# A change to a kernel

A Trainium2 kernel in Tile. Each change is traced through the code before it is run; then its result is given, and at the end why.

## The inputs

The reference program's inputs, by name, type and shape:

~~~text
x: float32 [6250, 256]
src: int32 [100000]
dst: int32 [100000]
L0_gnn_W: float32 [256, 256]
L0_mix_w_qkv: float32 [768, 256, 5]
L0_mix_bn_gamma: float32 [768]
L0_mix_bn_beta: float32 [768]
L0_mix_w_dw: float32 [768, 1, 5]
L0_mix_w_pw: float32 [768, 32, 1]
L0_mix_w_res: float32 [256, 512, 1]
L0_mix_b_res: float32 [256]
L0_ffn_W_gat: float32 [256, 16]
L0_ffn_att_src: float32 [4, 4]
L0_ffn_att_dst: float32 [4, 4]
L0_ffn_b_gat: float32 [16]
L0_ffn_ln_gamma: float32 [16]
L0_ffn_ln_beta: float32 [16]
L0_ffn_W1: float32 [4, 256, 512]
L0_ffn_b1: float32 [4, 512]
L0_ffn_W2: float32 [4, 512, 256]
L0_ffn_b2: float32 [4, 256]
L0_ffn_edge_index: int32 [2, 131072]
L1_gnn_W: float32 [2, 256, 256]
L1_gnn_b: float32 [2, 256]
L1_gnn_resW: float32 [256, 256]
L1_gnn_resb: float32 [256]
L1_mix_w_qkv: float32 [1536, 256]
L1_mix_w_out: float32 [256, 512]
L1_mix_b_out: float32 [256]
L1_ffn_gamma: float32 [256]
L1_ffn_beta: float32 [256]
L1_ffn_Wr: float32 [256, 8]
L1_ffn_br: float32 [8]
L1_ffn_W1: float32 [8, 256, 512]
L1_ffn_b1: float32 [8, 512]
L1_ffn_W2: float32 [8, 512, 256]
L1_ffn_b2: float32 [8, 256]
~~~

## The kernel

This version passes the check below. Parts that the changes do not touch are left out, as marked.

~~~python
import math
from contextlib import ExitStack, nullcontext
from types import SimpleNamespace
import concourse.bass as bass
import concourse.tile as tile
from concourse import mybir
from concourse._compat import with_exitstack
F32 = mybir.dt.float32
F32R = mybir.dt.float32r
BF16 = mybir.dt.bfloat16
I32 = mybir.dt.int32
U16 = mybir.dt.uint16
AF = mybir.ActivationFunctionType
ALU = mybir.AluOpType
AX = mybir.AxisListType
# ... lines 16 to 18 left out
PSUM = bass.MemoryType.PSUM
DRAM = bass.MemoryType.DRAM
P = 128
N = 6250
D = 256
NG = 49
NPAD = NG * P
LAST = N - (NG - 1) * P
NB = NG + 1
# ... lines 28 to 30 left out
ATANH_MAX = 0.5 * math.log((1.0 + MAXN32) / (1.0 - MAXN32))
# ... lines 32 to 38 stand in the diff
def chunks(total, size):
    return [(i, min(size, total - i)) for i in range(0, total, size)]
class Env:
    def __init__(self, ctx, tc):
        self.ctx, self.tc, self.nc = ctx, tc, tc.nc
        self.cp = ctx.enter_context(tc.tile_pool(name="consts", bufs=1))
        self.big = ctx.enter_context(tc.tile_pool(name="big", bufs=1))
        self.sp = ctx.enter_context(tc.tile_pool(name="small", bufs=2))
        self.dp = ctx.enter_context(tc.tile_pool(name="dram", bufs=1, space=DRAM))
        nc, cp = self.nc, self.cp
        self.iota = cp.tile([P, P], F32, name="iota")
        nc.gpsimd.iota(self.iota, pattern=[[1, P]], base=0, channel_multiplier=0,
                       allow_small_or_imprecise_dtypes=True)
        part = cp.tile([P, 1], F32, name="part")
        nc.gpsimd.iota(part, pattern=[[0, 1]], base=0, channel_multiplier=1,
                       allow_small_or_imprecise_dtypes=True)
        self.part = part
        self.ident = cp.tile([P, P], F32, name="ident")
        nc.vector.tensor_scalar(self.ident, self.iota, part, None, op0=ALU.is_equal)
        self.step = cp.tile([P, P], F32, name="step")
        nc.vector.tensor_scalar(self.step, self.iota, -1.0, part, op0=ALU.add, op1=ALU.is_equal)
        nc.vector.tensor_tensor(self.step, self.ident, self.step, op=ALU.subtract)
        nc.vector.tensor_scalar(self.step[:, :1], part, P - 1.0, None, op0=ALU.is_equal)
        nc.vector.tensor_scalar(self.step[:1, :1], self.step[:1, :1], 1.0, None, op0=ALU.add)
        nc.vector.tensor_scalar(self.step, self.step, 0.5, None, op0=ALU.mult)
# ... lines 64 to 66 left out
        nc.vector.tensor_scalar(self.valid, part, float(LAST), None, op0=ALU.is_lt)
# ... lines 68 to 79 left out
        shape = list(like.shape)
# ... lines 81 to 97 left out
        self.tc.keep_in_program_order(self.nc.scalar.preload_act_table_set("natural_log_exp_and_others"))
    def clip_factor(self, out, ss):
        self.rsqrt(out, ss, floor=1e-18, log=True)
        self.nc.vector.tensor_scalar(out, out, ATANH_MAX, 1.0, op0=ALU.mult, op1=ALU.min)
    def stats(self, mv, x):
        st = self.sp.tile([P, 6], F32, tag="bn6", bufs=4, name="bn6")
        self.nc.vector.bn_stats(st, x)
        self.nc.vector.bn_aggr(mv, st)
    def transpose2(self, out, x, pp, tag="tp", dve=False):
        nc = self.nc
        ps = pp.tile([P, 4, P], F32, tag=tag, bufs=2, name="tp")[:, :2]
# ... lines 109 to 133 left out
class Bitonic:
    def __init__(self, e, X, pp, F, streams):
        self.e, self.nc, self.X, self.pp, self.F, self.streams = e, e.nc, X, pp, F, streams
        self.cur = {s: 0 for s in streams}
        self.levels = (F * P - 1).bit_length()
        self.hold = {}
# ... lines 140 to 145 left out
        self.cur[s] = 1 - c
# ... lines 147 to 160 left out
        c, F = k - 7, self.F
# ... lines 162 to 170 left out
        for b0, n in chunks(s[1] - s[0], 4):
            ps = self.pp.tile([P, 512], F32, tag="srt", bufs=2, name="srt_ps")
# ... lines 173 to 180 left out
        self.hold[s] = r
# ... lines 182 to 185 left out
        for ps, b0, n in self.hold[s]:
# ... lines 187 to 193 left out
        D, nb = d // P, self.F // P
        at = {b0 + i: ps[:, i * P : (i + 1) * P] for s in self.streams for ps, b0, n in self.hold[s] for i in range(n)}
# ... lines 196 to 203 left out
    def wide(self, d):
        for s in self.streams:
            a, o = self.swap(s)
        F = self.F
        at = F // (2 * d) * 2 * d
# ... lines 209 to 212 left out
        if at < F:
            m = max(0, F - at - d)
            if m:
# ... lines 216 to 222 stand in the diff
            w += [lambda k=k, c=c, s=s: self.stage(s, 1 << c, k) for k in range(1, 7) for c in range(k - 1, -1, -1)]
            w += stages(s, 6) + [lambda s=s: self.turn(s, 8)]
        for k in range(8, self.levels + 1):
            top = k - 8
# ... lines 227 to 244 stand in the diff
        self.T = self.C + NG * run
        assert self.C % max(run, 1) == 0
        self.F = -(-self.T // P) * P
        nb = self.F // P
        self.streams = [(0, (nb + 1) // 2), ((nb + 1) // 2, nb)]
    def space(self, wp):
        self.X = [wp.tile([P, self.F], F32, name=f"{self.name}_X{i}") for i in range(2)]
    def load_edges(self, t, ap, fill, most):
        nc, C = self.e.nc, self.C
# ... lines 254 to 261 left out
    def prepare(self, wp, key_ap, other_ap, n_act=0):
        e, C, nc = self.e, self.C, self.e.nc
        X = self.X
# ... lines 265 to 280 left out
        nc, C = self.e.nc, self.C
        n_act = n_act // 8 * 8 if n_act < C else C
# ... lines 283 to 286 left out
    def count(self, wp, pp, deg, n_act=0):
        e, C, nc = self.e, self.C, self.e.nc
        n_act = n_act // 8 * 8 if n_act < C else C
        ps = [pp.tile([P, NG], F32, tag="srt", bufs=2, name=f"deg_ps{i}") if m else None
              for i, m in enumerate((n_act, C - n_act))]
# ... lines 292 to 297 left out
            og = wp.tile([P, NG, 8], BF16, tag="og", bufs=2, name="og")
# ... lines 299 to 304 left out
                        ol = wp.tile([P, 4, P], BF16, tag="ola", bufs=2, name="ol")
# ... lines 306 to 308 left out
                ol = wp.tile([P, P, 8], BF16, tag="s_t", bufs=2, name="ol")
# ... lines 310 to 320 left out
                d = pp.tile([P, NG], F32, tag="srt", bufs=2, name="runs_ps")
# ... lines 322 to 329 left out
        at = len(more) / (len(w) + 1)
        mixed, j = [], 0
# ... lines 332 to 343 left out
    def pads(self, wp, pp, deg):
        e, C, T, F, nc = self.e, self.C, self.T, self.F, self.e.nc
        X = self.X[0].bitcast(I32)
        ps = pp.tile([P, NG], F32, tag="srt", bufs=2, name="cnt_ps")
        nc.tensor.matmul(ps, e.ones, deg, start=True, stop=True)
        need_i = wp.tile([P, NG], I32, tag="need_i", name="need_i")
        nc.vector.tensor_scalar(need_i, ps, -1.0, None, op0=ALU.mult)
        nc.vector.tensor_scalar(need_i, need_i, self.run * P - 1, None, op0=ALU.bitwise_and)
        need = wp.tile([P, 2, NG], F32, tag="need", name="need")
        nc.vector.tensor_copy(need[:, 0], need_i)
        for r in range(self.run):
            nc.vector.tensor_scalar(need[:, 1], need[:, 0], -float(r * P), e.part, op0=ALU.add, op1=ALU.is_gt)
            at = wp.tile([P, NG], F32, tag="pad_at", name="pad_at")
            nc.vector.tensor_scalar(at, e.iota[:, :NG], 256.0, -256.0 * NG, op0=ALU.mult, op1=ALU.add)
            nc.vector.tensor_tensor(at, at, need[:, 1], op=ALU.mult)
# ... lines 359 to 366 left out
        nc, C = self.e.nc, self.C
# ... lines 368 to 372 left out
    def mark(self):
        X = self.X[0].bitcast(I32)
# ... lines 375 to 381 stand in the diff
        w += [(lambda i=i: count[i](), 2.0) for i in range(-(-self.C // 8) + 1)]
        if self.run:
            return w + [lambda: self.pads(wp, pp, deg)] + self.sort(pp) + [lambda: self.finish(wp)]
# ... lines 385 to 398 stand in the diff
        self.gidx, self.dl = K, other[:, :T]
        self.gts = wp.tile([1, T], I32, tag=f"{self.name}_lg", name=f"{self.name}_gts")
        nc.vector.tensor_scalar(self.gts, K[:1], 21, 63, op0=ALU.logical_shift_right, op1=ALU.bitwise_and)
        nc.vector.tensor_scalar(dl, K, 13, 255, op0=ALU.logical_shift_right, op1=ALU.bitwise_and)
        nc.vector.tensor_copy(self.dl, dl)
        nc.vector.tensor_scalar(K, K, 8191, None, op0=ALU.bitwise_and)
    def save_rows(self):
        X = self.X[self.net.cur[self.streams[0]]].bitcast(I32)
        self.rows = self.e.dp.tile([1, 1 + self.F * P + 1024], I32, name=f"{self.name}_rows")
        o = self.rows[0, 1 : 1 + self.F * P]
        self.e.nc.sync.dma_start(o.rearrange("(b q j) -> q b j", q=P, j=P), X.rearrange("q (b j) -> q b j", j=P))
    def groups(self, t, engines=(DVE,)):
        n = min(REGS, self.T - t)
        _, regs = self.e.nc.values_load_multi_w_load_instructions(
            self.gts[0:1, t : t + n], engines=list(engines), min_val=0, max_val=NG,
            skip_runtime_bounds_check_because="groups are below 49, or 49 for tiles that are none")
# ... lines 415 to 421 left out
class Tiles:
    run = 1
    def __init__(self, e, wp, kept, kept_g, name, t0, T):
        self.e, self.T = e, T
        t = wp.tile([P, 2, T], F32, name=f"{name}_kept")
        e.nc.sync.dma_start(t, kept[:, :, t0 : t0 + T])
        self.gidx, self.dl = t[:, 0].bitcast(I32), t[:, 1]
        self.gts = wp.tile([1, T], I32, name=f"{name}_gts")
        e.nc.sync.dma_start(self.gts, kept_g[:, t0 : t0 + T])
# ... lines 431 to 437 stand in the diff
    def __init__(self, e, name, n_edges):
        super().__init__(e, name, n_edges)
        self.bins = NG - self.LOW, NG * self.LOW
        self.T = self.C + self.bins[0]
        self.F = -(-(self.C + sum(self.bins)) // P) * P
        self.low0 = self.F - self.C - self.bins[1]
        self.trash = ((self.bins[0] << 21) | (128 << 13) | N)
        cp, dp = e.cp, e.dp
# ... lines 446 to 449 left out
        self.kept_l = dp.tile([P, 2, self.F - self.low0], BF16, name=f"{name}_kept_l")
        self.kept_s = dp.tile([P, self.F - self.low0], F32, name=f"{name}_kept_s")
    def temp(self, wp, shape, dt=I32):
        return wp.tile(shape, dt, tag="s_t", bufs=2, name="s_t")
    def prepare(self, wp, key_ap, other_ap, n_act=0):
        nc, C = self.e.nc, self.C
        key, code = (self.X[i].bitcast(I32)[:, :C] for i in (1, 0))
        t0, t1 = (self.temp(wp, [P, self.F - self.low0])[:, :C] for _ in range(2))
# ... lines 458 to 463 left out
        nc.vector.scalar_tensor_tensor(code, key, 2.0, t0, op0=ALU.mult, op1=ALU.subtract)
# ... lines 465 to 469 left out
        nc.vector.tensor_scalar(t1, oth, 7, None, op0=ALU.arith_shift_right)
# ... lines 471 to 476 left out
        nc.vector.tensor_tensor(t1, t1, code, op=ALU.bitwise_xor)
        nc.vector.tensor_tensor(t1, t1, t0, op=ALU.bitwise_and)
        nc.vector.tensor_tensor(code, code, t1, op=ALU.bitwise_xor)
    def begin_pairs(self, pp):
        self.pairs_ps = pp.tile([self.LOW, NG], F32, tag="srt", bufs=2, name="pairs_ps")
        self.counted = 0
    def end_pairs(self, wp):
        self.pairs = wp.tile([self.LOW, NG], F32, name="pairs")
        self.e.nc.vector.tensor_copy(self.pairs, self.pairs_ps)
    def count_pairs(self, wp, iota8, og, c0, n):
        nc, C = self.e.nc, self.C
        o = wp.tile([P, NG, 8], BF16, tag="og2", bufs=2, name="og2")
# ... lines 489 to 494 left out
    def pads(self, wp, pp, deg):
        e, C, F, nc, L = self.e, self.C, self.F, self.e.nc, self.LOW
        H, B = self.bins[0], sum(self.bins)
        ps = pp.tile([P, 512], F32, tag="srt", bufs=2, name="cnt_ps")
        nc.tensor.matmul(ps[:, :NG], e.ones, deg, start=True, stop=True)
        ps2 = pp.tile([P, 512], F32, tag="srt", bufs=2, name="cnt2_ps")
        for g in range(L):
            sel = wp.tile([L, P], F32, tag="og2", bufs=2, name="pairs_sel")
# ... lines 503 to 505 left out
        ni = wp.tile([P, B], I32, tag="ola", bufs=2, name="bins_i")
# ... lines 507 to 527 left out
        for b0, w in chunks(self.bins[1], P):
# ... lines 529 to 531 left out
        X = self.X[0].bitcast(I32)
# ... lines 533 to 540 left out
        nc, T, low = self.e.nc, self.T, slice(self.low0, self.F)
        K, o = K.bitcast(I32), other.bitcast(I32)
        t0, t1 = (self.temp(wp, [P, self.F - self.low0]) for _ in range(2))
        nc.vector.tensor_scalar(o[:, low], K[:, low], 15, 4095, op0=ALU.logical_shift_right, op1=ALU.bitwise_and)
        same = t1.bitcast(F32)
# ... lines 546 to 554 left out
        K, o, dl = K[:, :T], o[:, :T], other[:, :T]
        nc.vector.tensor_scalar(o, K, 21, 63, op0=ALU.logical_shift_right, op1=ALU.bitwise_and)
        gts = wp.tile([1, T], I32, tag=f"{self.name}_lg", name=f"{self.name}_gts")
# ... lines 558 to 561 left out
        nc.vector.tensor_scalar(K, K, 8191, None, op0=ALU.bitwise_and)
        nc.vector.tensor_scalar(K, K, float(N), None, op0=ALU.min)
# ... lines 564 to 567 left out
        self.main = Tiles(self.e, wp, self.kept, self.kept_g, f"{self.name}_m", 0, self.HIGH_TILES)
    def rest(self, wp):
        return Tiles(self.e, wp, self.kept, self.kept_g, f"{self.name}_r", self.HIGH_TILES, self.T - self.HIGH_TILES)
    def more(self, i):
        return self.e.nc.values_load(self.n_tiles[:, i : i + 1], min_val=0, max_val=self.F,
                                     skip_runtime_bounds_check_because="the sort has as many tiles")
class Pairs:
    def __init__(self, srt):
        self.e, self.srt = srt.e, srt
        self.blocks = srt.e.dp.tile([(srt.F + 1) * P, P], F32, name="pair_blocks")
    def clear(self, wp):
        z = wp.tile([P, P], F32, name="pair_z")
        self.e.nc.vector.memset(z, 0.0)
# ... lines 581 to 607 stand in the diff
                nc.vector.scalar_tensor_tensor(o[:, i], prev[0], same[:, t + i : t + i + 1], s.ps[:, i],
# ... lines 609 to 616 left out
    def sums(self, wp, pp, tag, table, acc):
# ... lines 618 to 634 left out
        def end():
            for k in range(2):
# ... lines 637 to 639 left out
                for i in range(L):
# ... lines 641 to 647 stand in the diff
        self.work = [w if isinstance(w, tuple) else (w, 1.0) for w in work]
        self.per = sum(w for _, w in self.work) / max(steps, 1)
        self.goal = self.done = 0.0
        self.at = 0
    def step(self):
        self.goal += self.per
        while self.at < len(self.work) and self.done + self.work[self.at][1] / 2 <= self.goal + 1e-6:
            f, w = self.work[self.at]
            with self.tc.high_priority(offset=self.ahead) if self.ahead else nullcontext():
                f()
            self.done += w
            self.at += 1
    def finish(self):
        while self.at < len(self.work):
# ... lines 662 to 670 stand in the diff
    for t in range(srt.T):
        with e.tc.high_priority(offset=ahead):
# ... lines 673 to 700 left out
def layernorm_terms(e, name):
    mv = e.cp.tile([P, NG, 2], F32, tag="ln_mv", name=f"{name}_mv")
    rs = e.cp.tile([P, NG], F32, tag="ln_rs", name=f"{name}_rs")
    nb = e.cp.tile([P, NG], F32, tag="ln_nb", name=f"{name}_nb")
    return mv, rs, nb
def layernorm_finish(e, mv, rs, nb):
    e.rsqrt(rs, mv[:, :, 1], bias=EPS)
    e.nc.vector.scalar_tensor_tensor(nb, mv[:, :, 0], -1.0, rs, op0=ALU.mult, op1=ALU.mult)
# ... lines 709 to 920 left out
    def finish(self, c4):
        e, nc = self.e, self.e.nc
        rn = self.wp.tile([P, NG], F32, name="m_rn")
        e.rsqrt(rn, self.ss, floor=1e-30)
        nc.vector.tensor_tensor(c4, self.ss, rn, op=ALU.mult)
        nc.scalar.activation(c4, c4, AF.Tanh)
        nc.vector.tensor_scalar(c4, c4, MAXN, None, op0=ALU.min)
        nc.vector.tensor_tensor(c4, c4, rn, op=ALU.mult)
def layer0_first(e, a, srts, router, pairs):
# ... lines 930 to 936 left out
    table = e.dp.tile([NPAD, D], F32, name="table0")
    mv, rs, nb = layernorm_terms(e, "ln0")
    with e.tc.tile_pool(name="p0", bufs=1) as wp, e.tc.tile_pool(name="p0_ps", bufs=1, space=PSUM) as pp:
        e.signs = Signs(e, wp)
        f = wp.tile([P, NG], F32, name="log_f")
        tscale = wp.tile([P, NG], F32, name="tscale")
        s_src.space(wp)
        s_gat.space(wp)
        mix = Mix0(e, wp, pp, hT, a)
        with e.tc.tile_pool(name="p0a", bufs=1) as w0:
            s_src.prepare(w0, a["src"], a["dst"], s_src.C * 28 // 100)
            router.clear(w0)
            pairs.clear(w0)
            for g0, n in chunks(NG, 4):
                load_nodes(e, acc[:, g0 : g0 + n], a["x"], g0, n)
            nc.vector.memset(acc[:, NG], 0.0)
            w0T = w0.tile([P, 2, D], F32, name="w0")
            nc.sync.dma_start(w0T, a["g0_WT"].rearrange("(k p) o -> p k o", p=P))
            for g in range(NG):
                e.stats(mv[:, g], acc[:, g])
            layernorm_finish(e, mv, rs, nb)
            ss = w0.tile([P, NG], F32, name="xn_ss")
            nc.vector.tensor_tensor(ss, rs, rs, op=ALU.mult)
            nc.vector.scalar_tensor_tensor(ss, mv[:, :, 1], float(D), ss, op0=ALU.mult, op1=ALU.mult)
            logmap_factor(e, w0, f, ss)
            nc.vector.tensor_tensor(rs, rs, f, op=ALU.mult)
            nc.vector.tensor_tensor(nb, nb, f, op=ALU.mult)
            for w in s_src.count(w0, pp, deg_s, s_src.C * 28 // 100):
                w()
            s_src.pads(w0, pp, deg_s)
            nc.vector.tensor_scalar(deg_s, deg_s, 1.0, None, op0=ALU.add)
            e.rsqrt(deg_s, deg_s)
            nc.vector.tensor_scalar(f, f, 0.25, None, op0=ALU.max)
            nc.vector.reciprocal(f, f)
            nc.vector.tensor_tensor(tscale, deg_s, f, op=ALU.mult)
            e.log_table()
            net = Interleave(s_src.sort(pp), 4 * NG)
            for g in range(NG):
                nc.scalar.activation(acc[:, g], acc[:, g], AF.Identity, bias=nb[:, g : g + 1], scale=rs[:, g : g + 1])
                e.transpose2(hT[:, g], acc[:, g], pp, tag="agg")
                net.step()
# ... lines 978 to 987 stand in the diff
            net.finish()
            s_src.finish(wp)
        with e.tc.tile_pool(name="p1", bufs=1, reuse_waits="tile") as w1:
# ... lines 991 to 997 stand in the diff
                x = w1.tile([P, 4, D], F32, tag="m_vv", bufs=2, name="x_in")
                load_nodes(e, x[:, :n], a["x"], g0, n)
                for j in range(n):
                    nc.vector.scalar_tensor_tensor(ft[:, g0 + j], ft[:, g0 + j], c4[:, g0 + j : g0 + j + 1], x[:, j],
                                                   op0=ALU.mult, op1=ALU.add)
    return ft, acc, deg_s
def normalize(e, out, xs, g, rs, nb):
    e.nc.scalar.activation(out, xs[:, g], AF.Identity, bias=nb[:, g : g + 1], scale=rs[:, g : g + 1])
# ... lines 1006 to 1031 left out
class Router:
    CH = 80
    def __init__(self, e, srt):
        self.e, self.srt = e, srt
        self.slots = srt.F * P
        assert srt.n == self.slots
        dram = lambda shape, name: e.dp.tile(shape, F32, name=name)
        self.table = dram([NPAD, 20], "gat_table")
        self.target = dram([NPAD, 4], "gat_target")
        self.at_first = dram([self.slots + NPAD, 4], "gat_first")
        self.sums = dram([self.slots + 1, 24], "gat_sums")
        self.carried = dram([NPAD + 2 * P, 24], "gat_carried")
        self.writes = []
        self.first_i = e.cp.tile([P, NG], I32, name="gat_first_i")
        self.last_i = e.cp.tile([P, NG], I32, name="gat_last_i")
        self.used = e.cp.tile([1, 1], I32, name="gat_used")
    def clear(self, wp):
        nc = self.e.nc
        z = wp.tile([P, 512], F32, name="gat_z")
        nc.vector.memset(z, 0.0)
# ... lines 1052 to 1059 stand in the diff
        v = self.carried[:].rearrange("(p r) c -> p r c", p=P)
        nc.sync.dma_start(v, none[:, None, :].to_broadcast(list(v.shape)))
# ... lines 1062 to 1314 left out
class Experts:
# ... lines 1316 to 1328 left out
    def run(self, xs, yT, gates, g0, n):
# ... lines 1330 to 1340 left out
        for x in range(E + 1):
# ... lines 1342 to 1351 left out
            if prev is not None:
                for j in range(n):
                    ps = pp.tile([P, 512], F32, tag="o", bufs=3, name="o_ps")
                    for hb in range(4):
                        nc.tensor.matmul(ps[:, :D], prev[:, hb, j * P : (j + 1) * P], self.w2[:, 4 * (x - 1) + hb],
                                         start=(hb == 0), stop=(hb == 3))
                    nc.vector.scalar_tensor_tensor(xs[:, g0 + j], ps[:, :D], gates[:, j, x - 1 : x], xs[:, g0 + j],
                                                   op0=ALU.mult, op1=ALU.add)
            prev = hid
def layer_stats(e, xs, name):
    mv, rs, nb = layernorm_terms(e, name)
    for g in range(NG):
        e.stats(mv[:, g], xs[:, g])
    layernorm_finish(e, mv, rs, nb)
    return rs, nb
class Experts0:
    def __init__(self, e, wp, pp, yT, a):
        self.e, self.wp, self.pp, self.yT, self.a = e, wp, pp, yT, a
        nc = e.nc
        self.out = e.dp.tile([NPAD, 4 * D], F32, name="f0_out")
        self.b1 = wp.tile([P, 16], F32, name="f0_b1")
        nc.sync.dma_start(self.b1, a["f0_b1"])
        self.b2 = wp.tile([P, 4, D], F32, name="f0_b2")
        nc.sync.dma_start(self.b2, row_bc(a["f0_b2"].rearrange("x d -> (x d)"), 4 * D))
    def work(self):
        w, old = [], None
        for x in range(4):
            w.append((lambda x=x: self.weights(x), 0.0))
            for g0, n in chunks(NG, 2):
                s = SimpleNamespace(x=x, g0=g0, n=n)
                for hb in range(4):
                    w.append((lambda s=s, hb=hb: self.hidden(s, hb), n))
                    if old is not None and hb % 2 and hb // 2 < old.n:
                        w.append((lambda s=old, j=hb // 2: self.result(s, j), 2.0))
                old = s
        return w + [(lambda s=old, j=j: self.result(s, j), 2.0) for j in range(old.n)]
# ... lines 1388 to 1404 left out
    def result(self, s, j):
        nc = self.e.nc
        ps = self.pp.tile([P, D], F32, tag="o", bufs=2, name="f0_o")
        for hb in range(4):
            nc.tensor.matmul(ps, s.hid[:, hb, j * P : (j + 1) * P], s.w2[:, hb], start=(hb == 0), stop=(hb == 3))
        nc.vector.tensor_tensor(s.y[:, j], ps, self.b2[:, s.x], op=ALU.add)
        if j == s.n - 1:
            nc.sync.dma_start(by_group(self.out, s.g0, s.n)[:, :, s.x * D : (s.x + 1) * D], s.y[:, : s.n])
def layer_stats(e, xs, name):
    mv, rs, nb = layernorm_terms(e, name)
    for g in range(NG):
        e.stats(mv[:, g], xs[:, g])
    layernorm_finish(e, mv, rs, nb)
    return rs, nb
def layer0_second(ctx, e, a, xs, acc, deg_s, router, s_dst, pairs):
    nc = e.nc
    deg_d = e.cp.tile([P, NG], F32, name="deg_d")
    inv_d = e.cp.tile([P, NG], F32, name="inv_d")
    gates = e.cp.tile([P, NG, 4], F32, name="gates0")
    mv, rs, nb = layernorm_terms(e, "ln1")
    yT = acc[:, :NG].rearrange("p g (k n) -> p g k n", k=2)
    wp = ctx.enter_context(e.tc.tile_pool(name="p2", bufs=1))
    with e.tc.tile_pool(name="p2a", bufs=1) as w0, e.tc.tile_pool(name="p2_ps", bufs=1, space=PSUM) as pp:
        router.weights(wp, a)
        ex = Experts0(e, w0, pp, yT, a)
        before = e.tc.tile_pool(name="p2p", bufs=1)
        w1 = before.__enter__()
# ... lines 1432 to 1434 left out
        for g0, n in chunks(NG, 7):
            gs = slice(g0, g0 + n)
            for g in range(g0, g0 + n):
                nc.vector.scalar_tensor_tensor(xs[:, g], acc[:, g], deg_s[:, g : g + 1], xs[:, g],
                                               op0=ALU.mult, op1=ALU.add)
                e.stats(mv[:, g], xs[:, g])
            e.rsqrt(rs[:, gs], mv[:, gs, 1], bias=EPS, log=True)
            nc.vector.scalar_tensor_tensor(nb[:, gs], mv[:, gs, 0], -1.0, rs[:, gs], op0=ALU.mult, op1=ALU.mult)
            for g in range(g0, g0 + n):
                y = w1.tile([P, D], F32, tag="y", bufs=2, name="y")
                normalize(e, y, xs, g, rs, nb)
# ... lines 1446 to 1467 left out
    wp1 = ctx.enter_context(e.tc.tile_pool(name="l1", bufs=1, reuse_waits="tile"))
    pp1 = ctx.enter_context(e.tc.tile_pool(name="l1_ps", bufs=1, space=PSUM))
# ... lines 1470 to 1473 left out
    with e.tc.tile_pool(name="p2t", bufs=1) as w0:
# ... lines 1475 to 1480 left out
        with e.tc.tile_pool(name="p2d", bufs=1, reuse_waits="tile") as w1, e.tc.tile_pool(name="p2d_ps", bufs=1, space=PSUM) as pp:
# ... lines 1482 to 1527 left out
class Conv1:
    def __init__(self, e, wp, pp, a, acc, xs, deg, inv):
        self.e, self.wp, self.pp, self.acc, self.xs, self.deg, self.inv = e, wp, pp, acc, xs, deg, inv
        self.tables = [e.dp.tile([NPAD, D], F32, name=f"table1_{l}") for l in range(2)]
        self.kept = e.dp.tile([NPAD, D], F32, name="kept")
        self.xT = xs.rearrange("p g (k n) -> p g k n", k=2)
        self.kept_xT = e.dp.tile([P, NG * D], F32, name="kept_xT")
        self.w = wp.tile([P, 3, 2, D], F32, name="g1_w")
        e.nc.sync.dma_start(self.w, a["g1_W"].rearrange("(t k p) o -> p t k o", p=P, k=2))
# ... lines 1537 to 1540 left out
    def first(self, g, x):
# ... lines 1542 to 1546 left out
        nc.scalar.activation(self.acc[:, g], ps, AF.Copy, scale=self.deg[:, g : g + 1])
        self.write(0, g)
# ... lines 1549 to 1558 stand in the diff
        self.deg2 = wp.tile([P, NG], F32, name="g1_deg2")
        nc.vector.tensor_tensor(self.deg2, self.deg, self.deg, op=ALU.mult)
# ... lines 1561 to 1569 left out
    def product(self, xT, w, bias):
        nc = self.e.nc
        ps = self.pp.tile([P, D], F32, tag="mm", bufs=2, name="g1_ps")
        for k in range(2):
            nc.tensor.matmul(ps, xT[:, k], w[:, k], start=(k == 0), stop=False)
        r = slice(32 * bias, 32 * bias + 1)
        nc.tensor.matmul(ps, self.e.ones[r], self.bias[r], start=False, stop=True)
        return ps
    def residual(self, l, g):
        nc = self.e.nc
        if l == 0:
            ps = self.product(self.xT[:, g], self.w[:, 2], 0)
            nc.vector.scalar_tensor_tensor(self.acc[:, g], ps, self.inv[:, g : g + 1], self.acc[:, g],
                                           op0=ALU.mult, op1=ALU.add)
        else:
            xT = self.wp.tile([P, 2, P], F32, tag="g1_xT", bufs=2, name="g1_xT")
            self.e.transpose2(xT, self.xs[:, g], self.pp)
            nc.scalar.activation(self.xs[:, g], self.product(xT, self.w[:, 2], 1), AF.Copy)
    def result(self, g):
        e, nc = self.e, self.e.nc
        x = self.wp.tile([P, D], F32, tag="rows", bufs=12, name="g1_x")
        nc.sync.dma_start(x, by_group(self.kept, g, 1)[:, 0])
        xT = self.wp.tile([P, 2, P], F32, tag="g1_xT", bufs=2, name="g1_xT")
        e.transpose2(xT, self.acc[:, g], self.pp)
        ps = self.pp.tile([P, D], F32, tag="mm", bufs=2, name="g1_ps")
        for k in range(2):
            nc.tensor.matmul(ps, xT[:, k], self.w[:, 1, k], start=(k == 0), stop=(k == 1))
# ... lines 1597 to 1605 stand in the diff
        m = wp.tile([P, 2, 16], F32, name="a_wm")
        nc.vector.tensor_reduce(m, self.wkv, axis=AX.X, op=ALU.add)
        nc.vector.tensor_scalar(m, m, 1.0 / 64, None, op0=ALU.mult)
# ... lines 1609 to 1617 stand in the diff
        wp, nc = self.wp, self.e.nc
# ... lines 1619 to 1627 stand in the diff
        for h in range(8):
# ... lines 1629 to 1631 left out
    def normalize(self, s):
        e, nc, st = self.e, self.e.nc, s.st
# ... lines 1634 to 1645 left out
    def matrix(self):
# ... lines 1647 to 1661 left out
        for k in range(2):
            ps = pp.tile([P, 512], F32, tag="kv", bufs=2, name="a_G_ps")
# ... lines 1664 to 1676 stand in the diff
    E = 8
    T = -(-2 * N // P) + 8
    TRASH = NPAD
    def __init__(self, e, wp, a):
        self.e, self.wp, self.a = e, wp, a
        nc, E = e.nc, self.E
        self.w1 = e.dp.tile([E * P, 1028], F32, name="f1_w1")
# ... lines 1684 to 1870 left out
def layer1_first(ctx, e, a, s_dst, conv):
    nc, acc = e.nc, conv.acc
    accf = acc.rearrange("p g d -> p (g d)")
    with ExitStack() as inner:
        wp = inner.enter_context(e.tc.tile_pool(name="l1a", bufs=1, reuse_waits="tile"))
        conv.biases(wp, a)
        conv.wp = wp
        pairs = conv.pairs
        many = s_dst.more(0)
        with e.tc.tile_pool(name="l1r", bufs=1) as w2:
            with e.tc.If(many > s_dst.HIGH_TILES):
                aggregate(e, s_dst.rest(w2), w2, conv.pp, conv.tables[0], accf, bufs=6)
            low = slice(s_dst.low0, s_dst.F - s_dst.LOW_TILES)
# ... lines 1884 to 1910 stand in the diff
            mv, rs, nb = layernorm_terms(e, "ln3")
            e.log_table()
            y = acc[:, :NG]
            def sums(gs):
                for g in range(gs.start, gs.stop):
                    conv.result(g)
                    e.stats(mv[:, g], conv.xs[:, g])
                for g0 in range(gs.start, gs.stop, 4):
                    n = min(4, gs.stop - g0)
                    nc.sync.dma_start(by_group(ex.out, g0, n), conv.xs[:, g0 : g0 + n])
# ... lines 1921 to 1945 left out
def layer1_second(e, ex, out):
    with e.tc.tile_pool(name="l2_ps", bufs=1, space=PSUM) as pp:
        with e.tc.tile_pool(name="l2a", bufs=1, reuse_waits="tile") as wp:
            ex.places(wp, pp)
        with e.tc.tile_pool(name="l2b", bufs=1, reuse_waits="tile") as wp:
# ... lines 1951 to 2009 left out
~~~

## The check

Each version is built for the chip and then run in the instruction-level simulator with its race detector on. The run must end, and the outputs must be finite and agree with the reference within bounds. A version can fail by a data race, a semaphore race, a deadlock, NaN or inf, wrong values, a read of memory that it has not written, or a refusal by the build. The simulator fills memory that was never written with NaN and refuses most reads of bytes that still belong to an earlier tile. Tile gives a tile its slot at its first write; tiles of one tag take their slots in the order in which the code first writes them, while other ready work may be reordered; a deadlock over slots is found when the kernel is built. The race detector takes semaphore waits and drains, with what follows from them, as order. Queue order serves between TensorE's matmuls and transposes, except in the row-tile case below; on another engine it does not order a compute instruction's write after an earlier compute instruction's read, whatever the distance. It also counts as data races, when nothing orders them, two engines on one PSUM bank and 32-partition quadrant, reads included; two matmuls from different row tiles of one tiling mode into one bank and quadrant; and two Pool instructions in which different Q7 cores both read or both write the same 16 partitions, the cores being counted from each operand's start partition. A wait on an engine's compute instruction covers its earlier compute instructions. Most reads of SBUF or PSUM bytes last written under another tensor's name are refused, padding included.

## Change 1, to the kernel above

~~~diff
--- before.py
+++ after.py
@@ -32,7 +32,7 @@
 FAR = -1e30
 REGS = 16
 SIGN = -0x80000000
-MAIN = 800
+MAIN = 788
 MARK = 0x20000000
 def row_bc(ap, n):
     return bass.AP(tensor=ap.tensor, offset=ap.offset, ap=[[0, P], [1, n]])
@@ -216,7 +216,7 @@
                 self.minmax(a[:, at : at + m], a[:, at + d : at + d + m], o[:, at : at + m], o[:, at + d : at + d + m])
             end = min(F, at + d)
             self.nc.scalar.activation(o[:, at + m : end], a[:, at + m : end], AF.Copy)
-    def work(self):
+    def work(self, run=0):
         w, S = [], self.streams
         stages = lambda s, top: [lambda c=c: self.stage(s, 1 << c) for c in range(top, -1, -1)]
         for s in S:
@@ -227,18 +227,25 @@
             if top > 6:
                 w.append(lambda top=top: self.first_wide(1 << top))
                 w += [lambda c=c: self.wide(1 << c) for c in range(top - 1, 6, -1)]
+            end = run.bit_length() - 1 if run and k == self.levels else 0
             for s in S:
                 if top > 6:
-                    w += stages(s, 6)
+                    w += stages(s, 6)[: 7 - end]
                 else:
                     w += [lambda s=s, top=top: self.first(s, 1 << top)] + stages(s, top - 1)
+                if run and k == self.levels:
+                    continue
                 w.append(lambda s=s: self.turn(s))
+            if run and k == self.levels:
+                break
             for s in S:
                 w += [lambda s=s: self.first(s, 64)] + stages(s, 5)
                 w.append(lambda s=s, k=k: self.turn(s, k + 1 if k < self.levels else None))
         return w
+ACTN = 50
+EARLY1 = 50
+EARLY4 = 30
 class Sorted:
-    PARTS = 2
     def __init__(self, e, name, n_edges, run=1):
         self.e, self.name, self.n, self.run = e, name, n_edges, run
         self.C = (n_edges + P - 1) // P
@@ -375,7 +382,7 @@
         self.e.nc.vector.tensor_tensor(X, X, self.e.signs.mark.to_broadcast([P, self.F]), op=ALU.bitwise_or)
     def all_work(self, wp, pp, key_ap, other_ap, deg):
         self.streams = [(0, self.F // P)]
-        n_act = self.C // self.PARTS
+        n_act = self.C * ACTN // 100
         w = [(lambda: None, 30.0), lambda: self.prepare(wp, key_ap, other_ap, n_act)]
         count = []
         w.append(lambda: count.extend(self.count(wp, pp, deg, n_act)))
@@ -385,14 +392,10 @@
         return w + [self.mark] + self.sort(pp) + [self.save_rows]
     def sort(self, pp):
         self.net = Bitonic(self.e, self.X, pp, self.F, self.streams)
-        return self.net.work()
+        return self.net.work(self.run)
     def finish(self, wp):
-        nc, T = self.e.nc, self.T
-        K = self.X[self.net.cur[self.streams[0]] ^ 1]
-        for s in self.streams:
-            for ps, b0, n in self.net.hold[s]:
-                nc.scalar.activation(K[:, b0 * P : (b0 + n) * P], ps[:, : n * P], AF.Copy)
-        self.decode(wp, K, self.X[self.net.cur[self.streams[0]]])
+        c = self.net.cur[self.streams[0]]
+        self.decode(wp, self.X[c], self.X[1 - c])
     def decode(self, wp, K, other):
         nc, T = self.e.nc, self.T
         K, dl = K.bitcast(I32)[:, :T], other.bitcast(I32)[:, :T]
@@ -431,7 +434,6 @@
     groups = Sorted.groups
 class Halves(Sorted):
     LOW = 4
-    PARTS = 1
     HIGH_TILES = 592
     LOW_TILES = 320
     FIRST = 48
@@ -581,27 +583,29 @@
         self.e.nc.sync.dma_start(self.blocks[self.srt.F * P :], z)
     def begin(self, wp):
         nc, e = self.e.nc, self.e
-        self.iota = wp.tile([P, P], BF16, name="pair_iota")
-        nc.vector.tensor_copy(self.iota, e.iota)
+        self.iota = wp.tile([P, P, 8], BF16, name="pair_iota")
+        nc.vector.tensor_copy(self.iota, e.iota[:, :, None].to_broadcast([P, P, 8]))
         self.so_far = wp.tile([P, P], F32, name="pair_so_far")
         nc.vector.memset(self.so_far, 0.0)
     def build(self, wp, pp, tag, t0, T, keep):
         nc, srt = self.e.nc, self.srt
-        lanes = wp.tile([P, 2, T], F32, name=f"pair_l{t0}")
+        lanes = wp.tile([P, 2, T], BF16, name=f"pair_l{t0}")
         same = wp.tile([P, T], F32, name=f"pair_s{t0}")
         c = slice(t0 - srt.low0, t0 - srt.low0 + T)
-        nc.gpsimd.dma_start(lanes, srt.kept_l[:, :, c])
+        nc.sync.dma_start(lanes, srt.kept_l[:, :, c])
         nc.sync.dma_start(same, srt.kept_s[:, c])
-        prev = [self.so_far]
+        prev, one = [self.so_far], [None]
         def first(s, t, n):
-            one = wp.tile([P, 2, 4, P], BF16, tag="pair_one", bufs=2, name="pair_one")
-            for i in range(2):
-                for j in range(n):
-                    nc.vector.tensor_scalar(one[:, i, j], self.iota, lanes[:, i, t + j : t + j + 1], None,
-                                            op0=ALU.is_equal)
+            if t % 8 == 0:
+                one[0] = wp.tile([P, 2, P, 8], BF16, tag="pair_one", bufs=2, name="pair_one")
+                m = min(8, T - t)
+                for i in range(2):
+                    nc.vector.tensor_tensor(one[0][:, i, :, :m], self.iota[:, :, :m],
+                                            lanes[:, i, None, t : t + m].to_broadcast([P, P, m]), op=ALU.is_equal)
             s.ps = pp.tile([P, 4, P], F32, tag=tag, bufs=2, name="pair_ps")
             for i in range(n):
-                nc.tensor.matmul(s.ps[:, i], one[:, 0, i], one[:, 1, i], start=True, stop=True)
+                nc.tensor.matmul(s.ps[:, i], one[0][:, 0, :, t % 8 + i], one[0][:, 1, :, t % 8 + i],
+                                 start=True, stop=True)
         def second(s, t, n):
             o = wp.tile([P, 4, P], F32, tag="pair_o", bufs=3, name="pair_o")
             for i in range(n):
@@ -641,7 +645,7 @@
                     nc.tensor.transpose(ps[:, i], o[:, i], self.e.ident)
                 v = acc[:, :L, k * P : (k + 1) * P]
                 nc.vector.tensor_tensor(v, v, ps, op=ALU.add)
-        return [(lambda g=g: step(g), 1.7) for g in range(NG)] + [(end, 1.0)]
+        return [(lambda g=g: step(g), 2.6) for g in range(NG)] + [(end, 2.0)]
 class Interleave:
     def __init__(self, work, steps, tc=None, ahead=0):
         self.tc, self.ahead = tc, ahead
@@ -662,9 +666,9 @@
             with self.tc.high_priority(offset=self.ahead) if self.ahead else nullcontext():
                 self.work[self.at][0]()
             self.at += 1
-def aggregate(e, srt, wp, pp, table, acc, works=(), bufs=8, ahead=1500, lag=0):
+def aggregate(e, srt, wp, pp, table, acc, works=(), bufs=8, ahead=1500, lag=0, early=0):
     nc = e.nc
-    il = [Interleave(list(w), srt.T, e.tc, first) for w, first in works]
+    il = [Interleave(list(w), srt.T - early, e.tc, first) for w, first in works]
     split = table.shape[1] == 2 * D
     dt = F32R if split else F32
     regs, done = None, []
@@ -978,10 +982,10 @@
             mix.batchnorm(acc, w0, net.step)
             for g in range(NG):
                 net.step()
-                ps = pp.tile([P, 512], F32, tag="mm", bufs=1, name="t0_ps")
+                ps = pp.tile([P, D], F32, tag="x", bufs=2, name="t0_ps")
                 for k in range(2):
-                    nc.tensor.matmul(ps[:, :D], hT[:, g, k], w0T[:, k], start=(k == 0), stop=(k == 1))
-                nc.scalar.activation(acc[:, g], ps[:, :D], AF.Copy, scale=tscale[:, g : g + 1])
+                    nc.tensor.matmul(ps, hT[:, g, k], w0T[:, k], start=(k == 0), stop=(k == 1))
+                nc.scalar.activation(acc[:, g], ps, AF.Copy, scale=tscale[:, g : g + 1])
                 if g % 4 == 3 or g == NG - 1:
                     g0, n = g // 4 * 4, g % 4 + 1
                     nc.sync.dma_start(by_group(table, g0, n), acc[:, g0 : g0 + n])
@@ -991,7 +995,7 @@
             mix.wp = w1
             gat = s_gat.all_work(w1, pp, a["edges"][1], a["edges"][0], deg_g) + [lambda: router.places(w1, pp, deg_g)]
             aggregate(e, s_src, w1, pp, table, acc.rearrange("p g d -> p (g d)"),
-                      ((gat, 400), (mix.work(), 0)), bufs=6)
+                      ((gat, 400), (mix.work(), 0)), bufs=6, early=EARLY1)
             mix.finish(c4)
             ft = hT.rearrange("p g k n -> p g (k n)")
             for g0, n in chunks(NG, 4):
@@ -1052,8 +1056,8 @@
         v = self.at_first[: self.slots].rearrange("(p a r) c -> p a (r c)", p=P, r=P)
         for i in range(v.shape[1]):
             nc.sync.dma_start(v[:, i], z)
-        v = self.sums[P * MAIN : self.slots].rearrange("(p a r) c -> p a (r c)", p=P, r=16)
-        nc.sync.dma_start(v, z[:, None, : 16 * 24].to_broadcast(list(v.shape)))
+        v = self.sums[P * MAIN : self.slots].rearrange("(p a r) c -> p a (r c)", p=P, r=4)
+        nc.sync.dma_start(v, z[:, None, : 4 * 24].to_broadcast(list(v.shape)))
         none = wp.tile([P, 24], F32, name="gat_none")
         nc.vector.memset(none, 0.0)
         nc.vector.memset(none[:, :4], FAR)
@@ -1549,10 +1553,16 @@
     def keep(self, g0, n):
         self.e.nc.sync.dma_start(self.kept_xT[:, g0 * D : (g0 + n) * D].rearrange("p (g d) -> p g d", d=D),
                                  self.xs[:, g0 : g0 + n])
+    def again(self, wp, g):
+        xT = wp.tile([P, 2, P], F32, tag="a_xT", bufs=3, name="a_xT")
+        self.e.nc.sync.dma_start(xT.rearrange("p k n -> p (k n)"), self.kept_xT[:, g * D : (g + 1) * D])
+        return xT
     def second(self, g):
         nc, acc = self.e.nc, self.acc
-        nc.vector.tensor_scalar(self.xs[:, g], acc[:, g], self.deg[:, g : g + 1], 0.0, op0=ALU.mult, op1=ALU.max)
-        nc.scalar.activation(acc[:, g], acc[:, g], AF.Relu, scale=self.deg2[:, g : g + 1])
+        if g % 5 < 2:
+            nc.scalar.activation(acc[:, g], acc[:, g], AF.Relu, scale=self.deg2[:, g : g + 1])
+        else:
+            nc.vector.tensor_scalar(acc[:, g], acc[:, g], self.deg2[:, g : g + 1], 0.0, op0=ALU.mult, op1=ALU.max)
         self.write(1, g)
     def biases(self, wp, a):
         nc = self.e.nc
@@ -1597,9 +1607,10 @@
         nc.vector.scalar_tensor_tensor(self.xs[:, g], ps, self.deg[:, g : g + 1], self.xs[:, g],
                                        op0=ALU.mult, op1=ALU.add)
         nc.vector.scalar_tensor_tensor(self.xs[:, g], self.xs[:, g], 0.0, x, op0=ALU.max, op1=ALU.add)
+ATT = 36
 class Attend1:
-    def __init__(self, e, wp, keep, pp, conv, a):
-        self.e, self.wp, self.pp, self.conv, self.a = e, wp, pp, conv, a
+    def __init__(self, e, wp, conv, a):
+        self.e, self.wp, self.conv, self.a = e, wp, conv, a
         nc = e.nc
         self.wkv = wp.tile([P, 2, 16, 64], F32, tag="a_wkv", name="a_wkv")
         nc.sync.dma_start(self.wkv.rearrange("p k h d -> p k (h d)"), a["a_wkvT"].rearrange("(k p) o -> p k o", p=P))
@@ -1609,9 +1620,10 @@
         nc.vector.tensor_tensor(self.wkv, self.wkv, m[:, :, :, None].to_broadcast([P, 2, 16, 64]), op=ALU.subtract)
         self.dots = wp.tile([P, 4, P], F32, name="a_dots")
         nc.vector.memset(self.dots, 0.0)
-        self.G = keep.tile([P, 2, D], F32, name="a_G")
-    def work(self):
-        s = [SimpleNamespace(g=g) for g in range(NG)]
+        self.G = wp.tile([P, 2, D], F32, name="a_G")
+    def work(self, pp, groups, again=False):
+        self.pp = pp
+        s = [SimpleNamespace(g=g, again=again) for g in groups]
         stages = (lambda s: self.features(s, 0), lambda s: self.features(s, 1), self.normalize, self.products)
         return staged([tuple(lambda s=s, f=f: f(s) for f in stages) for s in s], (2.2, 2.2, 1.0, 1.2))
     def features(self, s, j):
@@ -1619,9 +1631,10 @@
         if j == 0:
             s.kv = wp.tile([P, 2, 512], F32, tag="a_kv", bufs=3, name="a_kv")
             s.st = wp.tile([P, 3, 16], F32, tag="a_st", bufs=3, name="a_st")
+            s.xT = self.conv.again(wp, s.g) if s.again else self.conv.xT[:, s.g]
         ps = self.pp.tile([P, 512], F32, tag="kv", bufs=2, name="a_ps")
         for k in range(2):
-            nc.tensor.matmul(ps, self.conv.xT[:, s.g, k],
+            nc.tensor.matmul(ps, s.xT[:, k],
                              self.wkv[:, k, 8 * j : 8 * j + 8].rearrange("p h d -> p (h d)"),
                              start=(k == 0), stop=(k == 1))
         nc.scalar.activation(s.kv[:, j], ps, AF.Copy)
@@ -1664,13 +1677,11 @@
             for i in range(4):
                 nc.tensor.matmul(ps[:, :D], wq[:, i, k * P : (k + 1) * P], m1[:, i], start=(i == 0), stop=(i == 3))
             nc.vector.tensor_copy(self.G[:, k], ps[:, :D])
-    def result(self, wp, g):
-        conv, nc = self.conv, self.e.nc
+    def result(self, g):
+        conv, nc, wp = self.conv, self.e.nc, self.wp
         x = wp.tile([P, D], F32, tag="a_x", bufs=3, name="a_x")
         nc.sync.dma_start(x, by_group(conv.kept, g, 1)[:, 0])
-        xT = wp.tile([P, 2, P], F32, tag="a_xT", bufs=3, name="a_xT")
-        nc.sync.dma_start(xT.rearrange("p k n -> p (k n)"), conv.kept_xT[:, g * D : (g + 1) * D])
-        ps = conv.product(xT, self.G, 2)
+        ps = conv.product(conv.again(wp, g), self.G, 2)
         nc.vector.tensor_tensor(x, x, ps, op=ALU.add)
         nc.sync.dma_start(by_group(conv.kept, g, 1)[:, 0], x)
 class Experts1:
@@ -1884,27 +1895,32 @@
             with e.tc.If(s_dst.more(1) > s_dst.LOW_TILES):
                 for f, _ in pairs.build(w2, conv.pp, "tp", low.start, low.stop - low.start, True):
                     f()
+        mid = ExitStack()
+        att = Attend1(e, mid.enter_context(e.tc.tile_pool(name="att", bufs=1, reuse_waits="tile")), conv, a)
         with e.tc.tile_pool(name="l1b", bufs=1) as w2, e.tc.tile_pool(name="l1b_ps", bufs=1, space=PSUM) as p2:
-            att = Attend1(e, w2, wp, p2, conv, a)
             e.log_table()
             work = blend(pairs.build(w2, conv.pp, "tp", low.stop, s_dst.LOW_TILES, False),
-                         att.work(),
+                         att.work(p2, range(ATT)),
                          [(lambda g=g: conv.residual(0, g), 1.3) for g in range(NG)],
                          [(lambda c=c: conv.keep(*c), 0.0) for c in chunks(NG, 7)])
-            work += pairs.sums(w2, conv.pp, "tp", conv.tables[0], acc) + [(att.matrix, 6.0)]
+            work += pairs.sums(w2, conv.pp, "tp", conv.tables[0], acc)
             aggregate(e, s_dst.main, wp, conv.pp, conv.tables[0], accf, ((work, 0),), bufs=12, lag=6)
         for g in range(NG):
             conv.second(g)
+        for g in range(NG):
+            nc.vector.tensor_scalar(conv.xs[:, g], acc[:, g], conv.inv[:, g : g + 1], None, op0=ALU.mult)
         ex = Experts1(e, ctx.enter_context(e.tc.tile_pool(name="f1", bufs=1, side="right", reuse_waits="tile")), a)
         with e.tc.tile_pool(name="l1q", bufs=1) as w2:
             with e.tc.If(many > s_dst.HIGH_TILES):
                 aggregate(e, s_dst.rest(w2), w2, conv.pp, conv.tables[1], accf, bufs=6)
         with e.tc.tile_pool(name="l1d", bufs=1) as w2, e.tc.tile_pool(name="l1d_ps", bufs=1, space=PSUM) as p2:
-            work = pairs.sums(w2, p2, "kv", conv.tables[1], acc)
-            work += [(lambda g=g: att.result(w2, g), 1.3) for g in range(NG)]
+            work = att.work(p2, range(ATT, NG), True) + [(att.matrix, 6.0)]
+            work += pairs.sums(w2, p2, "kv", conv.tables[1], acc)
+            work += [(lambda g=g: att.result(g), 1.3) for g in range(NG)]
             work += [(lambda g=g: conv.residual(1, g), 1.7) for g in range(NG)] + [lambda: ex.router(w2, p2)]
             work += [(lambda x=x: ex.weights(w2, p2, x), 1.0) for x in range(ex.E)]
-            aggregate(e, s_dst.main, wp, conv.pp, conv.tables[1], accf, ((work, 0),), bufs=12, lag=6)
+            aggregate(e, s_dst.main, wp, conv.pp, conv.tables[1], accf, ((work, 0),), bufs=12, lag=6, early=EARLY4)
+        mid.close()
         ex.second_weights(ctx.enter_context(e.tc.tile_pool(name="f1w", bufs=1, side="right", reuse_waits="tile")))
         with (e.tc.tile_pool(name="l1e", bufs=1, reuse_waits="tile") as w2,
               e.tc.tile_pool(name="l1e_ps", bufs=1, space=PSUM) as p2):
~~~

### Trace

1. Inventory, in diff order.
 - `MAIN` goes from 800 to 788.
 - `Bitonic.work(run)`: the last level stops after the column stages.
 - `ACTN`, `EARLY1` and `EARLY4` are new; `PARTS` goes from `Sorted` (2) and `Halves` (1).
 - `all_work`: `n_act = self.C * ACTN // 100`, feeding `prepare` and `count` (PSUM tag `srt`).
 - `finish`: decodes `X[c]` with no PSUM copy.
 - `Pairs`: `pair_iota` is [P,P,8], `lanes` is BF16, `pair_one` is [P,2,P,8]; the sums weights change.
 - `aggregate(early)`.
 - `layer0_first`: tag `mm` becomes `x`, bufs 2.
 - `Router.clear`: r=4.
 - `Conv1`: `again`, and `second` split between two engines.
 - `Attend1`: pool `att`, groups 0..35 in `l1b`, 36..48 in `l1d`.

2. `MAIN` and the clear. `P*MAIN` = 100864. Each partition of the cleared view holds F-788 rows. F is a multiple of 128 and 788 = 4*197, so r=4 divides; 16 would not. The source is 96 of the 512 columns of `gat_z`. The view still begins at `P * MAIN`, so no row between 788 and 800 is missed. Other uses of `MAIN` are left out.

3. Is the early end of the sort valid? With `top = k - 8`, merge bit k-1 is column distance 2^(k-8), so a column is an aligned set of 128 elements. For run=1, `end` = 0 and `stages(s, 6)[:7]` runs distances 64 to 1. For run=2, `end` = 1 and distance 1 is dropped, leaving two-column sets. `pads` rounds each count to `self.run * P`, so each set has one group. Order inside it affects neither `self.gts` (row 0 of a homogeneous column) nor a sum over the tile. For run=0, `if run and ...` is never true and `save_rows` sees the old path.

4. Which buffer holds the result? Both streams run the same swaps, and each stage ends in `self.cur[s] = 1 - c`, so the data are in `X[cur]`. The new `finish` passes this and uses the other as scratch. The skipped last turn had argument `None`, so no further direction change was asked of it; its body is left out. Bits 21 to 26 are extracted under masks that drop `MARK` at bit 29.

5. `Pairs.build`. At t=0, m=8 and both one-hots are written for eight tiles; the matmuls use indices 0..3. At t=4 no new tile is made and indices 4..7 are used. At t=316 of 320, t%8=4 and the tile from t=312 serves. For shorter T, m = `min(8, T - t)` covers exactly the columns read. `lanes` and `kept_l` are both BF16, so the sync DMA makes no cast; the Trainium skill's DMA page binds casts to GpSimd. Lane integers up to 128 are exact in BF16. The matmul operands step 8 elements within a partition, with partitions in dim 0.

6. `Conv1.second`. Formerly xs was relu(acc*deg); now it is relu(acc*deg²)*inv. `residual(0)` adds `ps*inv` to a sum later scaled by deg, which fits inv = 1/deg. The xs loop precedes the conditional aggregate into `accf`, so it sees the correct acc. Values close up to rounding.

7. Attention split. Groups 36..48 read `kept_xT`, which all the `keep` chunks wrote in `l1b` before the xs loop overwrites xs. `a_xT` has three slots; features 0 and 1 are adjacent stages, so the rotation fits. `matrix` follows all features. `dots` and `G` live in `att`, closed after `l1d`. No PSUM tile is made in `__init__`, so none visibly spans the closed `l1b_ps`; `products` is left out. The SBUF total cannot be formed.

8. `early` makes the divisor `srt.T - early`: 592-30 = 562 for the main tiles. Work finishes sooner and the list order is kept. Tag `x` with two banks in `p0_ps` replaces `mm` with one; the other users of that pool are left out, so the bank sum stays open.

9. `n_act` for `Halves`. Before, `PARTS = 1` gave n_act = C. Then `ps = [pp.tile([P, NG], F32, tag="srt", bufs=2, ...) if m else None for i, m in enumerate((n_act, C - n_act))]` gave one tile and one None. Now n_act is about C/2, so both tiles exist, as for plain `Sorted`.

10. Does a third `srt` tile live beside them? `Halves` has `self.pairs_ps = pp.tile([self.LOW, NG], F32, tag="srt", bufs=2, ...)`. `self.counted = 0` and `count_pairs(self, wp, iota8, og, c0, n)` show that it accumulates chunk by chunk along with the degree count; `end_pairs` copies it out afterwards. Before: `deg_ps0` and `pairs_ps`, 2 of 2 slots. After: `deg_ps0`, `deg_ps1` and `pairs_ps`, 3 for 2 slots.

11. Could one be released before the third is first written? If all ACT chunks ran first, `deg_ps0` could be copied out early and pass on its slot. But `at = len(more) / (len(w) + 1)` and `mixed, j = [], 0` show a list being blended. If it blends the two engines' chunks, both degree accumulators open in the first few chunks and stay open to the last. The third tile's first matmul then needs a slot whose release waits for chunks that themselves contain pair matmuls. That is likely a cycle. The body of the blend is left out.

12. The `runs_ps` tile of `count` is also `srt`. Plain `Sorted` passes with two degree tiles, so `runs_ps` must take a slot after one is copied out. That path never had `pairs_ps` open, so it does not vouch for `Halves`.

13. Weighing. Sort end, pair batching, the DRAM reread of xT and the rescaling close on printed lines. The place that does not close is the `Halves` count: three long accumulators on a two-slot tag, where the removed `PARTS = 1` had held it to two. The forecast is a slot deadlock found at build, softened by the unseen order of the chunks. Bank or SBUF overflow comes second.

Verdict before the run: it deadlocks (chance of passing: 40 in 100).

### Result

The version deadlocked.

~~~text
DeadlockException: Deadlock detected!
Tile ol_20797 (needed by I-20798, InstActivation from kernel.py::313) is waiting for a slot of tag 'ola' of pool 'p2b' (bufs=2); all of that tag's slots are held by ol_20690, ol_20699.
Tile deg_ps0_20606 (needed by I-20692, InstMatmult from kernel.py::302) is waiting for a slot of tag 'srt' of pool 'p2_ps' (bufs=2); all of that tag's slots are held by deg_ps1_20607, pairs_ps_20610.
Tile og_20888 (needed by I-20889, InstTensorTensor from kernel.py::306) is waiting for a slot of tag 'og' (without tag= or offset=, a tile's tag is its name) of pool 'p2b' (bufs=2); all of that tag's slots are held by og_20678, og_20785.
Tile ol_21114 (needed by I-21115, InstTensorTensor from kernel.py::317) is waiting for a slot of tag 's_t' of pool 'p2b' (bufs=2); all of that tag's slots are held by ol_20900, ol_21007.
Tile og2_20997 (needed by I-20998, InstTensorTensor from kernel.py::491) is waiting for a slot of tag 'og2' (without tag= or offset=, a tile's tag is its name) of pool 'p2b' (bufs=2); all of that tag's slots are held by og2_20890, og2_20938.
If the tiles on a line above must be live at the same time, raise bufs= for their tag or give some of them another tag.
  line 2022, in kernel: with _tile.TileContext(nc, schedule_with_timeline_sim=True) as tc:
~~~

## Trying a fix

Steps 9 and 10 found this: `deg_ps0_20606`, needed by the matmul I-20692, waits for `srt` of `p2_ps` (bufs=2), held by `deg_ps1_20607` and `pairs_ps_20610`. The lost `PARTS = 1` must return as a per-class share, 100 for `Halves`; a third bank rests on unseen PSUM space.

~~~diff
--- before.py
+++ after.py
@@ -243,8 +243,8 @@
                 w.append(lambda s=s, k=k: self.turn(s, k + 1 if k < self.levels else None))
         return w
-ACTN = 50
 EARLY1 = 50
 EARLY4 = 30
 class Sorted:
+    ACTN = 50
     def __init__(self, e, name, n_edges, run=1):
         self.e, self.name, self.n, self.run = e, name, n_edges, run
@@ -383,5 +383,5 @@
     def all_work(self, wp, pp, key_ap, other_ap, deg):
         self.streams = [(0, self.F // P)]
-        n_act = self.C * ACTN // 100
+        n_act = self.C * self.ACTN // 100
         w = [(lambda: None, 30.0), lambda: self.prepare(wp, key_ap, other_ap, n_act)]
         count = []
@@ -435,4 +435,5 @@
 class Halves(Sorted):
     LOW = 4
+    ACTN = 100
     HIGH_TILES = 592
     LOW_TILES = 320
~~~

`Halves` again gets `n_act = C`, so `deg_ps1` is None and `deg_ps0` and `pairs_ps` fill the two slots, as in the passing kernel; plain `Sorted` keeps 50. No space is added. The remaining risk is a fault hidden behind this one: PSUM tags shared in `l1d_ps`, or the sort's early end under left-out lines. Passing is more likely than not. Chance of passing: 77 in 100.

The patched version passed the check.

The run confirms that with `ACTN = 100` for `Halves` the slot deadlock is gone, and that no second fault of the kind the forecast feared shows in the check; it was not run on a chip. The patch cures the fault for the check. It gives up the split of the degree count in `Halves`. Since `C * 50 // 100` is `C // 2`, `all_work` again gives both classes the `n_act` they had before the change. The change's other hunks passed together and were not tested one by one.

## Why change 1 failed

The deciding rule is that tiles of one tag which must be live together may not outnumber its `bufs`. It comes from the message; the count of three comes from the code, and the message names the same three tiles.

On a chip. The build stops while the instructions are being ordered, so no program exists and nothing reaches a chip.

The trace in hindsight. The verdict was right. Steps 9 and 10 decided it.

Step 11 supposed that "both degree accumulators open in the first few chunks". In fact one opened beside the pair accumulator, and the other never got a slot. Its cycle, a first matmul waiting on holders whose later chunks cannot go on, fits the message, which shows further tags with every slot held. That step rested on the left-out blend.

Step 13 put "Bank or SBUF overflow" second. The patched version builds and passes with pool `att`, tag `x` and the new pair tiles in place, so the totals that steps 7 and 8 left open do fit.

To carry over. When a change may alter how many tiles of one tag must be live together, in PSUM or in SBUF, recount them for every subclass, including those that other methods put on the tag, against `bufs`. A removed class constant may have been what kept the number down.
